# A change to a kernel

A Trainium2 kernel in raw Bass. Each change is traced through the code before it is run; then its result is given, and at the end why.

## The reference

~~~python
import numpy as np
import jax
import jax.numpy as jnp
def _softmax(x, axis=-1):
    return jax.nn.softmax(x, axis=axis)
def _gelu(x):
    return jax.nn.gelu(x, approximate=True)
def _silu(x):
    return jax.nn.silu(x)
def _sigmoid(x):
    return jax.nn.sigmoid(x)
def _layernorm(x, axis=-1, eps=1e-05):
    m = jnp.mean(x, axis=axis, keepdims=True)
    v = jnp.var(x, axis=axis, keepdims=True)
    return (x - m) / jnp.sqrt(v + eps)
def _scatter_add(tgt, idx, src, axis=0):
    return tgt.at[idx].add(src)
def _segment_sum(src, seg, n):
    return jax.ops.segment_sum(src, seg, n)
kernel_name = 'mk_gnn_preln_d1_gnn_r8_11b4d7'
def setup_inputs(seed: int=0):
    np.random.seed(seed)
    _w = jnp.asarray
    def _rec_inputs():
        import jax
        import jax.numpy as jnp
        _gk = jax.random.key(seed)
        x = -0.0003713 + 1 * jax.random.normal(jax.random.fold_in(_gk, 1), (12500, 128), jnp.float32)
        src = jax.random.randint(jax.random.fold_in(_gk, 2), (200000,), 0, 12500, jnp.int32)
        dst = jax.random.randint(jax.random.fold_in(_gk, 3), (200000,), 0, 12500, jnp.int32)
        _o = jnp.argsort(dst, stable=True)
        src = src[_o]
        dst = dst[_o]
        return (x, src, dst)
    x, src, dst = _rec_inputs()
    def _L0_gnn_setup():
        import jax, jax.numpy as jnp
        import numpy as np
        N_NODES, N_EDGES, D_FEAT = (12500, 62500, 128)
        key = jax.random.key(seed)
        k1, k2, k3, k4 = jax.random.split(key, 4)
        feat = jax.random.normal(k1, (N_NODES, D_FEAT), dtype=jnp.float32)
        W = jax.random.normal(k2, (D_FEAT, 2 * D_FEAT), dtype=jnp.float32) * 0.05
        b = jnp.zeros((D_FEAT,), dtype=jnp.float32)
        src = jax.random.randint(k3, (N_EDGES,), 0, N_NODES)
        dst = jax.random.randint(k4, (N_EDGES,), 0, N_NODES)
        return {'feat': feat, 'W': W, 'b': b, 'src': src, 'dst': dst}
    _L0_gnn_all = _L0_gnn_setup()
    _L0_gnn_in = {k: v for k, v in _L0_gnn_all.items() if k in ('W', 'b')}
    del _L0_gnn_all
    return {'x': x, 'src': src, 'dst': dst, 'L0_gnn_W': _L0_gnn_in['W'], 'L0_gnn_b': _L0_gnn_in['b']}
def reference(x, src, dst, L0_gnn_W, L0_gnn_b):
    import jax
    import jax.numpy as jnp
    def _L0_gnn_ref(feat, W, b, src, dst):
        import jax, jax.numpy as jnp
        import numpy as np
        N_NODES, N_EDGES, D_FEAT = (12500, 62500, 128)
        N = feat.shape[0]
        degs = jax.ops.segment_sum(jnp.ones(dst.shape, dtype=feat.dtype), dst, num_segments=N)
        norm = jnp.maximum(degs, 1.0) ** (-0.5)
        edge_in = jnp.concatenate([feat[dst], feat[src]], axis=-1)
        msg = edge_in @ W.T + b
        msg = (norm[src] * norm[dst])[:, None] * msg
        return jax.ops.segment_sum(msg, dst, num_segments=N)
    h = jnp.maximum(_layernorm(x, axis=-1), 0.0)
    x = x + _L0_gnn_ref(h, L0_gnn_W, L0_gnn_b, src, dst)
    return x
_drawn_inputs = setup_inputs
def setup_inputs(seed=0):
    import zlib
    import numpy as np
    out = dict(_drawn_inputs(seed))
    spreads = {'L0_gnn_b': (0.0, 0.1)}
    factors = {}
    for name, (base, spread) in spreads.items():
        noise = np.random.default_rng([zlib.crc32(name.encode()), seed]).standard_normal(out[name].shape)
        drawn = base * np.exp(spread * noise) if base else spread * noise
        out[name] = jnp.asarray(drawn.astype(out[name].dtype))
    for name, factor in factors.items():
        out[name] = (out[name] * factor).astype(out[name].dtype)
    return out
~~~

## The kernel

This version passes the check below. Parts that the changes do not touch are left out, as marked.

~~~python
import concourse.bass as bass
from concourse import mybir
from contextlib import ExitStack
def gnn_layer(nc, x, src, dst, W, b, out):
    f32, bf16, i32 = mybir.dt.float32, mybir.dt.bfloat16, mybir.dt.int32
    ALU = mybir.AluOpType
    ACT = mybir.ActivationFunctionType
    AX = mybir.AxisListType
    N, D = x.shape
    E = src.shape[0]
    P = 128
    TILES = -(-N // P)
    LAST_ROWS = N - (TILES - 1) * P
    SPC = 16
    STEP_E = SPC * P
    STEPS = -(-E // STEP_E)
    CH = STEPS * SPC
    REAL_CH = -(-E // P)
    LAST_CH = REAL_CH - (STEPS - 1) * SPC
    FULL_ROWS = E // STEP_E
    LIST_LOADS = 48 if FULL_ROWS >= 16 else 32
    TAIL_E = E - FULL_ROWS * STEP_E
    NPC = N * P // E
    GC = 8
    GROUPS = CH // GC
    WIN = P
    BACK = (WIN - NPC) // 2
    GW = WIN + NPC * (GC - 1)
    PAD = P // 2
    COLS = TILES * P + 2 * PAD
    ROW = D + 4
    EPS = 1e-5
    FAR = -32768.0
    BATCHES = 7
    PASSES = 7
    CUTS = [0] + [TILES // PASSES * (i + 1) - 1 for i in range(PASSES - 1)] + [TILES]
    ORDER = [6, 5, 0, 1, 2, 3, 4]
    EARLY = [6, 5]
    STAT_GROUPS = [(CUTS[5], CUTS[7]), (CUTS[0], CUTS[2]), (CUTS[2], CUTS[4]), (CUTS[4], CUTS[5])]
    DB, DA = 16, 12
    CB = 4
    PC = CH // PASSES
    PW = (PC // GC - 1) * 4 + DA
    HOT_PASSES = [(0, 2), (2, 4), (4, 6), (6, 7)]
    HPC = 2 * PC
    Q = COLS // DB
    ES = 6 if STEPS > 40 else 1
    EC, EG = ES * SPC, ES * SPC // GC
    ET = -(-((EG - 1) * NPC * GC - BACK + GW) // P)
    LATE = ES + EG + 2
    assert ET == ES + 1 and LATE + ET < STEPS - 1
    BOUNDS = [ES, ES + 1, ES + 2, ES + 3] + ([ES + EG - 1, ES + EG] if ES > 1 else []) + [ES + EG + 1, LATE, LATE + ET, STEPS - 1, STEPS]
    BOUNDS = sorted(set(BOUNDS))
    TQ = P // DB
    assert D == P and NPC == 8 and STEPS == TILES and TILES % PASSES == 0 and CH == PASSES * PC
    assert E % P == P // 2 and PAD % DB == 0
    assert PAD + TILES * P <= COLS and (GROUPS - 1) * NPC * GC + PAD - BACK + GW <= COLS
    row_of = lambda a, t, k: a[t * P:(t + k) * P, :].rearrange("(t p) d -> p t d", p=P)
    table = nc.dram_tensor("table", (TILES * P, ROW), f32, kind="Internal").ap()
    ctx = ExitStack()
    with ctx:
        sb = lambda name, shape, dt: ctx.enter_context(nc.sbuf_tensor(name, shape, dt))
        sem = lambda name: ctx.enter_context(nc.semaphore(name))
        banks = [ctx.enter_context(nc.psum_tensor(f"bank{i}", [P, 512], f32)) for i in range(8)]
        AG = sb("AG", [P, max(COLS, TILES * ROW)], f32)
        SR = sb("SR", [P, COLS], f32)
        EX = sb("EX", [P, EC * ROW], f32)
        xrows = AG[:, 0:TILES * ROW].rearrange("p (t r) -> p t r", r=ROW)
        xall, H = xrows[:, :, 0:D], xrows
        ER = EX[:, :].rearrange("p (j r) -> p j r", r=ROW)
        SP_ROW = 96
        GO = sb("GO", [P, SPC * (ROW + WIN)], f32)
        raw0 = EC * ROW - 3 * STEP_E
        FREE = raw0 // ROW
        src_raw, src_f, digits_raw = (EX[0:STEPS, raw0 + i * STEP_E:raw0 + (i + 1) * STEP_E] for i in range(3))
        dst_raw, dst_f = (GO[0:STEPS, i * STEP_E:(i + 1) * STEP_E] for i in range(2))
        dst_raw, src_raw = dst_raw.bitcast(i32), src_raw.bitcast(i32)
        b_raw = digits_raw[:, 0:STEP_E // 2].bitcast(bf16)
# ... lines 79 to 87 left out
        ident = sb("ident", [P, P], f32)
        w_in = sb("w_in", [P, 2 * D], f32)
        wT = sb("wT", [P, 2 * D], f32)
        brow = sb("brow", [1, D + 1], f32)
# ... lines 92 to 108 left out
        pick = sb("pick", [64, 2 * P - DB], f32)
        step_node = sb("step_node", [P, STEPS], f32)
        chunk_node = sb("chunk_node", [P, SPC], f32)
        row_i = sb("row_i", [64, 1], i32)
        counting = sb("counting", [P, Q + PW * (CB + 1)], f32)
        cnt = counting[0:64, 0:Q]
        part = counting[0:64, Q:Q + PW]
        own = counting[0:64, Q + PW:Q + PW * (CB + 1)].rearrange("p (q c) -> p q c", c=CB)
        deg_sb = sb("deg_sb", [P, P], f32)
        deg = sb("deg", [P, TILES], f32)
        root = sb("root", [P, TILES], f32)
        norm = sb("norm", [P, TILES], f32)
        idx = sb("idx", [P, SPC], i32)
        G = GO[:, 0:SPC * ROW].rearrange("p (j r) -> p j r", r=ROW)
        OH = GO[:, SPC * ROW:SPC * (ROW + WIN)].rearrange("p (j n) -> p j n", n=WIN)
        waste = GO[:, 0:CH // 2].bitcast(bf16)
        h_st = sb("h_st", [P, ROW], f32)
        x_st = sb("x_st", [P, D], f32)
        a_st = sb("a_st", [P, P], f32)
        s_st = sb("s_st", [1, P], f32)
        hT = sb("hT", [P, P], f32)
        t1 = sb("t1", [P, D], f32)
        o_st = sb("o_st", [P, D], f32)
        grel = sb("grel", [P, GC], f32)
        early_raw, early_f = a_st[0:EC, :].bitcast(i32), hT[0:EC, :]
        early_idx = sb("early_idx", [P, EC], i32)
        tile_i = x_st[:, 0:EC].bitcast(i32)
        tile_f = deg_sb[:, 0:EC]
        wide = first[:, 0:GC * P]
        at_place = wide.bitcast(f32)
        early_oh = counting[:, 0:GC * WIN].rearrange("p (j n) -> p j n", n=WIN)
        found = stats[:, :, :].rearrange("p t k -> p (t k)")[:, 0:GC // 2 * TILES].rearrange("p (j t) -> p j t", t=TILES)
        e_stats = sb("e_stats", [P, GC, 6], f32)
        e_mean2, e_dif, e_var, e_std, e_rstd, e_norm, e_scl, e_off = (
            sb(f"e_{name}", [P, GC], f32) for name in ("mean2", "dif", "var", "std", "rstd", "norm", "scl", "off"))
        scr = SR[:, :]
        digit_b = scr[:, 0:CH // 2].bitcast(bf16)
        digit_a = scr[:, CH // 2:CH].bitcast(bf16)
        hot_b = scr[:, CH:CH + DB * HPC // 2].bitcast(bf16).rearrange("p (m v c) -> p m v c", m=HPC // CB, c=CB)
        o0 = CH + DB * HPC // 2
        hot_a = scr[:, o0:o0 + DA * HPC // 2].bitcast(bf16).rearrange("p (m v c) -> p m v c", m=HPC // CB, c=CB)
        o0 += DA * HPC // 2
        b_i, a_i = (scr[0:STEPS, o0 + i * STEP_E:o0 + (i + 1) * STEP_E].bitcast(i32) for i in range(2))
        n_i, lo_i, hi_i = (scr[:, i * CH:(i + 1) * CH].bitcast(i32) for i in range(3))
        lo_f, hi_f = (scr[:, i * CH:(i + 1) * CH] for i in range(3, 5))
# ... lines 154 to 168 left out
        src_float = sem("src_float")
        w_turned = sem("w_turned")
        w_ready = sem("w_ready")
        dst_turned = sem("dst_turned")
# ... lines 173 to 224 left out
        e_hot = sem("e_hot")
        e_used = sem("e_used")
        e_added = sem("e_added")
        consts_float = sem("consts_float")
        root_ready = sem("root_ready")
        var_ready = sem("var_ready")
        std_ready = sem("std_ready")
        ln_ready = sem("ln_ready")
        table_done = sem("table_done")
        sums_clear = sem("sums_clear")
        idx_ready = sem("idx_ready")
        waited = sem("waited")
        landed = [sem(f"landed{i}") for i in range(SPC)]
        hot = sem("hot")
        chunk_used = sem("chunk_used")
        group_added = sem("group_added")
        h_loaded = sem("h_loaded")
        x_loaded = sem("x_loaded")
        h_turned = sem("h_turned")
        hT_ready = sem("hT_ready")
        staged = sem("staged")
        fin_mm = sem("fin_mm")
        t1_done = sem("t1_done")
        out_ready = sem("out_ready")
        stored = sem("stored")
        SUM_A, SUM_B, SUM_E, LOOK, TURN, SELF, FIN, NODES = banks
        agg_ps = [SUM_A, SUM_B, SUM_E]
        s_ps = [bank[:, 256:512] for bank in agg_ps]
        def wait_prior(eng, what, value):
            if not (isinstance(value, int) and value == 0):
                eng.wait_ge(what, value)
        def walk(eng, step):
            for a, b in zip(BOUNDS, BOUNDS[1:]):
                if b - a == 1:
                    step(a, a)
                else:
                    with eng.Fori(a, b) as i:
                        step(i, a)
        look_group = lambda i, a: i - ES if a < ES + EG else None
        sum_group = lambda i, a: i - ES - 1 if ES < a <= ES + EG else None
        add_group = lambda i, a: i - ES - 2 if ES + 2 <= a < LATE else None
        done_tile = lambda i, a: i - 2 if a - 2 >= ET else None
        late_tile = lambda i, a: i - LATE if LATE <= a < LATE + ET else None
        def order(i, a):
            if a < LATE:
                return i - 2 - ET
            return LATE - 2 - ET + 2 * (i - LATE) if a < LATE + ET else i - 2
        def next_order(i, a):
            return order(i, a) + (2 if late_tile(i, a) is not None else 1)
        def rows_of(t):
            return LAST_ROWS if isinstance(t, int) and t == TILES - 1 else P
        def flag_value(eng):
            eng.wait_ge(flag_ready, 1)
            return eng.value_load(flag_i[0:1, 0:1], min_val=0, max_val=1)
        block = ctx.enter_context(nc.Block())
        @block.sync
        def _(sp):
            def load_list(raw, lst, list_in, pads):
                k = FULL_ROWS // 16 * 16
                if k:
                    sp.dma_start(raw[0:k, :], lst[0:k * STEP_E].rearrange("(s e) -> s e", e=STEP_E)).then_inc(list_in, 16)
                sp.wait_ge(edge_pads, pads)
                sp.dma_start(raw[k:FULL_ROWS, :], lst[k * STEP_E:FULL_ROWS * STEP_E].rearrange("(s e) -> s e", e=STEP_E)).then_inc(list_in, 16)
                sp.dma_start(raw[FULL_ROWS:STEPS, 0:TAIL_E], lst[FULL_ROWS * STEP_E:E].rearrange("(s e) -> s e", s=1)).then_inc(list_in, 16)
            sp.dma_start(early_raw, src[0:EC * P].rearrange("(c e) -> c e", e=P)).then_inc(early_in, 16)
            load_list(dst_raw, dst, dst_in, 1)
            for i in ORDER:
                t0, t1 = CUTS[i], min(CUTS[i + 1], TILES - 1)
                sp.dma_start(xall[:, t0:t1, :], row_of(x, t0, t1 - t0)).then_inc(x_in[i], 16)
                if t1 == TILES - 1:
                    sp.wait_ge(consts, 2)
                    sp.dma_start(xall[0:LAST_ROWS, TILES - 1, :], x[(TILES - 1) * P:N, :]).then_inc(x_in[i], 16)
                if i == 6:
                    load_list(src_raw, src, src_in, 2)
            sp.dma_start(w_in[:, :], W).then_inc(w_loaded, 16)
            sp.dma_start(brow[0:1, 0:D], b.rearrange("(a d) -> a d", a=1)).then_inc(w_loaded, 16)
            for i, rows, n in ((0, act_rows, 1), (1, act_rows, 2), (2, act_rows, 3), (3, act_rows, 4),
                               (5, dve_rows, 1), (4, act_rows, 5), (6, dve_rows, 2)):
                sp.wait_ge(rows, n)
                sp.dma_start(row_of(table, CUTS[i], CUTS[i + 1] - CUTS[i]), H[:, CUTS[i]:CUTS[i + 1], :]).then_inc(table_done, 16)
            sp.wait_ge(table_done, 16 * BATCHES)
            quick = flag_value(sp)
            with sp.If(quick == 0):
                sp.dma_start(xall[:, 0:TILES - 1, :], row_of(x, 0, TILES - 1)).then_inc(x_again, 16)
                sp.dma_start(xall[0:LAST_ROWS, TILES - 1, :], x[(TILES - 1) * P:N, :]).then_inc(x_again, 16)
                sp.wait_ge(all_rows, 1)
                sp.dma_start(row_of(table, 0, TILES), H).then_inc(table_again, 16)
                sp.wait_ge(table_again, 16)
            def load_rows(t, n):
                r = rows_of(t)
                wait_prior(sp, h_turned, n)
                sp.dma_start(h_st[0:r, :], table[bass.ds(t * P, r), :]).then_inc(h_loaded, 16)
                wait_prior(sp, t1_done, n)
                sp.dma_start(x_st[0:r, :], x[bass.ds(t * P, r), :]).then_inc(x_loaded, 16)
            def store_rows(t, n):
                r = rows_of(t)
                sp.wait_ge(out_ready, n + 1)
                sp.dma_start(out[bass.ds(t * P, r), :], o_st[0:r, :]).then_inc(stored, 16)
            def step(i, a):
                t, late = done_tile(i, a), late_tile(i, a)
                if t is None:
                    return
                n = order(i, a)
                if late is not None:
                    load_rows(late, n + 1)
                    store_rows(t, n)
                    load_rows(i - 1, n + 2)
                    store_rows(late, n + 1)
                else:
                    load_rows(i - 1, n + 1)
                    store_rows(t, n)
            with sp.If(quick == 1):
                load_rows(ET, 0)
                walk(sp, step)
                load_rows(TILES - 1, TILES - 1)
                store_rows(TILES - 2, TILES - 2)
                store_rows(TILES - 1, TILES - 1)
            with sp.Else():
# ... lines 343 to 348 left out
                store_rows(TILES - 1, TILES - 1)
            sp.wait_ge(stored, 16 * TILES)
        @block.gpsimd
        def _(pool):
# ... lines 353 to 363 left out
            for c in range(EC):
# ... lines 365 to 368 left out
                pool.indirect_dma_start(ER[:, c, 0:D], None, x[:, :],
                                        bass.IndirectOffsetOnAxis(ap=early_idx[:, c:c + 1], axis=0)).then_inc(early_landed, 16)
            quick = flag_value(pool)
            pool.wait_ge(table_done, 16 * BATCHES)
            def gather(j):
                pool.indirect_dma_start(G[:, j, :], None, table[:, :],
                                        bass.IndirectOffsetOnAxis(ap=idx[:, j:j + 1], axis=0)).then_inc(landed[j], 16)
            with pool.If(quick == 1):
                def step(i, a):
                    for j in range(LAST_CH if a == STEPS - 1 else SPC):
                        if j % GC == 0:
                            pool.wait_ge(idx_ready, 2 * (i - ES) + j // GC + 1)
                            pool.sem_inc(waited)
                        if a > ES and j % 4 == 0:
                            pool.wait_ge(chunk_used, (i - ES - 1) * SPC + j + 4)
                            pool.sem_inc(waited)
                        gather(j)
# ... lines 386 to 399 left out
        def _(act):
# ... lines 401 to 406 left out
            for half in range(2):
                h = slice(half * STEP_E // 2, (half + 1) * STEP_E // 2)
                last = nc.scalar.activation(a_raw[:, h], a_i[:, h], ACT.Identity, bias=a_first[0:STEPS, half:half + 1])
            last.then_inc(digits_float, 1)
            for k in range(4):
# ... lines 412 to 420 left out
            def deviations(g):
                s = slice(*STAT_GROUPS[g])
                act.wait_ge(var_ready, g + 1)
                nc.scalar.activation(std[:, s], var[:, s], ACT.Sqrt).then_inc(std_ready, 1)
            def roots(i, n):
                s = slice(CUTS[i], CUTS[i + n])
                act.wait_ge(deg_ready, i + n)
                nc.scalar.activation(root[:, s], deg[:, s], ACT.Sqrt).then_inc(root_ready, 1)
            def normalize(i, scale, offset, ready):
                for t in range(CUTS[i], CUTS[i + 1]):
                    last = nc.scalar.activation(H[:, t, 0:D], xall[:, t, :], ACT.Relu,
                                                scale=scale[:, t:t + 1], bias=offset[:, t:t + 1])
                last.then_inc(ready, 1)
            deviations(0)
            for k in range(4):
                act.wait_ge(src_turned, k + 1)
                last = nc.scalar.copy(
                    srci[:, :].rearrange("p (s j) -> p j s", j=SPC)[:, 4 * k:4 * k + 4, :],
                    banks[k][:, 0:4 * STEPS].rearrange("p (j s) -> p j s", j=4))
            last.then_inc(src_ready, 1)
            act.wait_ge(rel_ready, 1)
# ... lines 442 to 459 left out
            normalize(3, scl, off, act_rows)
            act.wait_ge(w_turned, 1)
            nc.scalar.copy(wT[:, :], banks[6][:, 0:2 * D]).then_inc(w_ready, 1)
            roots(4, 2)
# ... lines 464 to 468 left out
            def hand_idx(i, half):
                nc.scalar.copy(idx[:, half * GC:(half + 1) * GC],
                               srci[:, bass.ds(i * SPC + half * GC, GC)]).then_inc(idx_ready, 1)
            def turned_h(t, n):
                r = rows_of(t)
                act.wait_ge(h_turned, n + 1)
                nc.scalar.copy(hT[:, 0:r], TURN[:, 0:r]).then_inc(hT_ready, 1)
            def stage(t, n, adds, added=group_added):
                act.wait_ge(added, adds)
                wait_prior(act, fin_mm, n)
                nc.scalar.copy(a_st[:, :], AG[:, bass.ds(t * P + PAD, P)])
                nc.scalar.copy(s_st[:, :], SR[SP_ROW:SP_ROW + 1, bass.ds(t * P + PAD, P)]).then_inc(staged, 1)
            with act.If(quick == 1):
                def load_wide(e):
                    act.dma_start(wide, src[bass.ds(e * GC * P, GC * P)].rearrange("(o e) -> o e", o=1)
                                  .broadcast_to([P, GC * P])).then_inc(wide_in, 16)
                def early_rows(e):
                    act.wait_ge(e_scl_ready, e + 1)
                    wait_prior(act, e_used, GC * e)
                    nc.scalar.copy(ER[:, 0:GC, D:D + 1].rearrange("p j o -> p (j o)"), e_norm[:, :])
                    for j in range(GC):
                        last = nc.scalar.activation(ER[:, j, 0:D], ER[:, bass.ds(GC * e + j, 1), 0:D].rearrange("p o d -> p (o d)"),
                                                    ACT.Relu, scale=e_scl[:, j:j + 1], bias=e_off[:, j:j + 1])
                    last.then_inc(e_rows, 1)
                def step(i, a):
                    e, late, ahead = look_group(i, a), late_tile(i, a), a < STEPS - 1
                    if done_tile(i, a) is not None:
                        turned_h(i - 2, order(i, a))
                    if late is not None:
                        turned_h(late, order(i, a) + 1)
                        stage(late, order(i, a) + 1, EG, e_added)
                    if sum_group(i, a) is not None:
                        early_rows(sum_group(i, a))
                    if ahead:
                        act.wait_ge(chunk_used, (i - ES) * SPC + GC)
                        hand_idx(i + 1, 0)
                    if e is not None:
                        act.wait_ge(e_var_ready, e + 1)
                        nc.scalar.activation(e_std[:, :], e_var[:, :], ACT.Sqrt).then_inc(e_std_ready, 1)
                    if a - 1 >= ET:
                        stage(i - 1, next_order(i, a), 2 * i + 1 - EG)
                    if ahead:
                        act.wait_ge(chunk_used, (i - ES + 1) * SPC)
                        hand_idx(i + 1, 1)
                    if a + 1 < ES + EG and e is not None:
                        act.wait_ge(looked_up, 2 * (e + 1))
                        load_wide(e + 1)
                load_wide(0)
                hand_idx(ES, 0)
                hand_idx(ES, 1)
                walk(act, step)
                turned_h(TILES - 2, TILES - 2)
                stage(TILES - 1, TILES - 1, GROUPS - EG)
                turned_h(TILES - 1, TILES - 1)
            with act.Else():
                act.wait_ge(all_norm, 1)
                nc.scalar.activation(root[:, :], deg[:, :], ACT.Sqrt).then_inc(all_norm, 1)
                act.wait_ge(all_scaled, 1)
                act.wait_ge(table_done, 16 * BATCHES)
                act.wait_ge(x_again, 32)
                with act.Fori(0, TILES) as t:
                    nc.scalar.activation(H[:, bass.ds(t, 1), 0:D].rearrange("p o d -> p (o d)"),
                                         xall[:, bass.ds(t, 1), :].rearrange("p o d -> p (o d)"), ACT.Relu,
                                         scale=scl[:, bass.ds(t, 1)], bias=off[:, bass.ds(t, 1)]).then_inc(tile_again, 1)
                act.wait_ge(tile_again, TILES)
                act.sem_inc(all_rows)
                with act.Fori(0, GROUPS) as g:
                    act.wait_ge(all_summed, g * TILES + 1)
                    nc.scalar.copy(idx[:, 0:GC], srci[:, bass.ds(g * GC, GC)]).then_inc(idx_ready, 1)
                stage(0, 0, GROUPS * TILES + 1, all_added)
                turned_h(0, 0)
                with act.Fori(1, TILES - 1) as t:
                    stage(t, t, GROUPS * TILES + 1, all_added)
                    turned_h(t, t)
                stage(TILES - 1, TILES - 1, GROUPS * TILES + 1, all_added)
                turned_h(TILES - 1, TILES - 1)
        @block.vector
        def _(dve):
            count = [0]
            def link(ins):
                count[0] += 1
                ins.then_inc(dve_step, 1)
                dve.wait_ge(dve_step, count[0])
            V = nc.vector
            tail = slice(FULL_ROWS // 32 * 32, STEPS)
            V.memset(dst_raw[tail, TAIL_E:STEP_E], N - 1).then_inc(edge_pads, 1)
            V.memset(src_raw[tail, TAIL_E:STEP_E], 0).then_inc(edge_pads, 1)
# ... lines 556 to 566 left out
            def statistics(i):
                dve.wait_ge(x_in[i], 16 if i < BATCHES - 1 else 32)
                for t in range(CUTS[i], CUTS[i + 1]):
                    last = V.bn_stats(stats[:, t, :], xall[:, t, :])
                return last
            def variances(i):
                s = slice(*STAT_GROUPS[i])
                V.tensor_tensor(mean2[:, s], stats[:, s, 1], stats[:, s, 4], ALU.add)
                V.tensor_tensor(dif[:, s], stats[:, s, 1], stats[:, s, 4], ALU.subtract)
                link(V.tensor_tensor(var[:, s], stats[:, s, 2], stats[:, s, 5], ALU.add))
                V.tensor_scalar(var[:, s], var[:, s], 1.0 / D, EPS, ALU.mult, ALU.add)
                link(V.scalar_tensor_tensor(out=dif[:, s], in0=dif[:, s], scalar=0.25, in1=dif[:, s],
                                            op0=ALU.mult, op1=ALU.mult))
                V.tensor_tensor(var[:, s], var[:, s], dif[:, s], ALU.add).then_inc(var_ready, 1)
            def scales(i):
                s = slice(*STAT_GROUPS[i])
                dve.wait_ge(std_ready, i + 1)
                link(V.reciprocal(rstd[:, s], std[:, s]))
                V.scalar_tensor_tensor(out=nmr[:, s], in0=mean2[:, s], scalar=-0.5, in1=rstd[:, s],
                                       op0=ALU.mult, op1=ALU.mult).then_inc(ln_ready, 1)
            def hot_digits(n):
                p0, p1 = HOT_PASSES[n]
                if n:
                    dve.wait_ge(counted, p0)
                cs = slice(p0 * PC, p1 * PC)
                m = (p1 - p0) * PC // CB
                for v in range(DB):
                    V.tensor_single_scalar(hot_b[:, 0:m, v, :], digit_b[:, cs].rearrange("p (m c) -> p m c", c=CB), float(v), ALU.is_equal)
                for v in range(DA):
                    last = V.tensor_single_scalar(hot_a[:, 0:m, v, :], digit_a[:, cs].rearrange("p (m c) -> p m c", c=CB), float(v), ALU.is_equal)
                last.then_inc(hot_ready, 1)
            def cut_pass(i):
                q0 = i * (PC // GC) * 4
                dve.wait_ge(counted, i + 1)
                link(V.tensor_tensor(own[:, :, :], banks[4 + i % 2][0:64, 0:PW * CB].rearrange("p (q c) -> p q c", c=CB),
                                     diag[:, :].unsqueeze(1).broadcast_to([64, PW, CB]), ALU.mult))
                link(V.tensor_reduce(part[:, :], own[:, :, :], AX.X, ALU.add))
                if i:
                    dve.wait_ge(cnt_added, i)
                V.tensor_tensor(cnt[:, q0:q0 + PW], cnt[:, q0:q0 + PW], part[:, :], ALU.add).then_inc(cnt_added, 1)
            def degrees(i):
                dve.wait_ge(deg_turned, i + 1)
                s = slice(CUTS[i], CUTS[i + 1])
                V.tensor_single_scalar(deg[:, s], banks[7][:, s], 1.0, ALU.max).then_inc(deg_ready, 1)
            def norms(i, n, count, rows=True):
                s = slice(CUTS[i], CUTS[i + n])
                dve.wait_ge(root_ready, count)
                link(V.reciprocal(norm[:, s], root[:, s]))
                if rows:
                    V.tensor_tensor(scl[:, s], rstd[:, s], norm[:, s], ALU.mult)
                    V.tensor_tensor(off[:, s], nmr[:, s], norm[:, s], ALU.mult)
                V.tensor_copy(H[:, s, D:ROW], norm[:, s].unsqueeze(2).broadcast_to([P, CUTS[i + n] - CUTS[i], ROW - D])
                              ).then_inc(scale_ready, 1)
            def scale_rows(i, n):
                s = slice(CUTS[i], CUTS[i + 1])
                dve.wait_ge(pre_ready, n)
                V.tensor_tensor(H[:, s, 0:D], H[:, s, 0:D], norm[:, s].unsqueeze(2).broadcast_to([P, CUTS[i + 1] - CUTS[i], D]),
                                ALU.mult).then_inc(dve_rows, 1)
# ... lines 625 to 638 left out
            link(V.tensor_tensor(first[:, :].rearrange("p (s j) -> p s j", j=SPC),
                                 step_node[:, :].unsqueeze(2).broadcast_to([P, STEPS, SPC]),
                                 chunk_node[:, :].unsqueeze(1).broadcast_to([P, STEPS, SPC]), ALU.add))
            rel_v = rel[:, :].rearrange("p (s j) -> p j s", j=SPC)
            first_v = first[:, :].rearrange("p (s j) -> p j s", j=SPC)
            for k in range(4):
                dve.wait_ge(dst_turned, k + 1)
                last = V.tensor_tensor(rel_v[:, 4 * k:4 * k + 4, :],
                                       banks[4 + k][:, 0:4 * STEPS].rearrange("p (j s) -> p j s", j=4),
                                       first_v[:, 4 * k:4 * k + 4, :], ALU.subtract)
            last.then_inc(rel_ready, 1)
# ... lines 650 to 700 left out
            with dve.If(quick == 0):
# ... lines 702 to 710 left out
                with dve.Fori(0, GROUPS) as g:
                    dve.wait_ge(all_counted, g + 1)
                    for j in range(GC):
                        V.tensor_scalar(hot_lo[:, j, :], nodes[:, :], lo_f[:, bass.ds(g * GC + j, 1)], None, ALU.is_equal)
                        last = V.tensor_scalar(hot_hi[:, j, :], nodes[:, :], hi_f[:, bass.ds(g * GC + j, 1)], None, ALU.is_equal)
                    last.then_inc(all_hot_ready, 1)
                dve.wait_ge(all_counted, GROUPS + 1)
                V.tensor_copy(deg_sb[0:TILES, :], banks[4][0:TILES, 0:P]).then_inc(rows_counted, 1)
                dve.wait_ge(deg_turned, PASSES + 1)
                V.tensor_single_scalar(deg[:, :], banks[7][:, 0:TILES], 1.0, ALU.max).then_inc(all_norm, 1)
                dve.wait_ge(all_norm, 2)
                V.reciprocal(norm[:, :], root[:, :]).then_inc(all_norm, 1)
                dve.wait_ge(all_norm, 3)
                dve.wait_ge(table_done, 16 * BATCHES)
                V.tensor_tensor(scl[:, :], rstd[:, :], norm[:, :], ALU.mult)
                V.tensor_tensor(off[:, :], nmr[:, :], norm[:, :], ALU.mult)
                V.tensor_copy(H[:, :, D:ROW], norm[:, :].unsqueeze(2).broadcast_to([P, TILES, ROW - D])).then_inc(all_scaled, 1)
            V.tensor_copy(NODES[:, 0:WIN], nodes[:, :]).then_inc(bank_nodes, 1)
            dve.wait_ge(bank_nodes, 1)
            def finish(t, n):
                r = rows_of(t)
                dve.wait_ge(fin_mm, n + 1)
                dve.wait_ge(x_loaded, 16 * (n + 1))
                V.scalar_tensor_tensor(out=t1[0:r, :], in0=SELF[0:r, 0:D], scalar=FIN[0:r, D:D + 1], in1=x_st[0:r, :],
                                       op0=ALU.mult, op1=ALU.add).then_inc(t1_done, 1)
                dve.wait_ge(t1_done, n + 1)
                wait_prior(dve, stored, 16 * n)
                V.scalar_tensor_tensor(out=o_st[0:r, :], in0=FIN[0:r, 0:D], scalar=norm[0:r, bass.ds(t, 1)],
                                       in1=t1[0:r, :], op0=ALU.mult, op1=ALU.add).then_inc(out_ready, 1)
            with dve.If(quick == 1):
                clear = EG * NPC * GC + PAD - BACK + GW - NPC * GC
                dve.wait_ge(table_done, 16 * BATCHES)
                V.memset(AG[:, 0:clear], 0.0)
                V.memset(SR[SP_ROW:SP_ROW + 1, 0:clear], 0.0).then_inc(sums_clear, 1)
                dve.wait_ge(sums_clear, 1)
                def hots(i, half, k, prior):
                    for j in range(half * GC, half * GC + k):
                        if prior and j % 4 == 0:
                            dve.wait_ge(chunk_used, (i - ES - 1) * SPC + j + 4)
                        V.tensor_scalar(OH[:, j, :], NODES[:, 0:WIN], rel[:, bass.ds(i * SPC + j, 1)], None,
                                        ALU.is_equal).then_inc(hot, 1)
                def add(g, half, k=GC, prior=True):
                    w = WIN + NPC * (k - 1)
                    at = g * (NPC * GC) + PAD - BACK
                    dve.wait_ge(chunk_used, (g - EG) * GC + k)
                    if prior:
                        dve.wait_ge(group_added, g - EG)
                    old = min(GW - NPC * GC, w)
                    for sums, ps in ((AG[:, :], agg_ps[half][:, :]),
                                     (SR[SP_ROW:SP_ROW + 1, :], s_ps[half][SP_ROW:SP_ROW + 1, :])):
                        last = V.tensor_tensor(sums[:, bass.ds(at, old)], sums[:, bass.ds(at, old)], ps[:, 0:old], ALU.add)
                        if w > old:
                            last = V.tensor_copy(sums[:, bass.ds(at + old, w - old)], ps[:, old:w])
                    last.then_inc(group_added, 1)
                LINKS = 7
                def mine(ins, e, c):
                    ins.then_inc(early_step, 1)
                    dve.wait_ge(early_step, e * LINKS + c)
                def early_places(e):
                    dve.wait_ge(wide_in, 16 * (e + 1))
                    mine(V.tensor_single_scalar(wide, wide, P - 1, ALU.bitwise_and), e, 1)
                    V.tensor_scalar(at_place, wide, place[:, 0:1], None, ALU.is_equal).then_inc(place_ready, 1)
                def early_variances(e):
                    for j in range(GC):
                        last = V.bn_stats(e_stats[:, j, :], ER[:, bass.ds(GC * e + j, 1), 0:D].rearrange("p o d -> p (o d)"))
                    mine(last, e, 2)
                    V.tensor_tensor(e_mean2[:, :], e_stats[:, :, 1], e_stats[:, :, 4], ALU.add)
                    V.tensor_tensor(e_dif[:, :], e_stats[:, :, 1], e_stats[:, :, 4], ALU.subtract)
                    mine(V.tensor_tensor(e_var[:, :], e_stats[:, :, 2], e_stats[:, :, 5], ALU.add), e, 3)
                    V.tensor_scalar(e_var[:, :], e_var[:, :], 1.0 / D, EPS, ALU.mult, ALU.add)
                    mine(V.scalar_tensor_tensor(out=e_dif[:, :], in0=e_dif[:, :], scalar=0.25, in1=e_dif[:, :],
                                                op0=ALU.mult, op1=ALU.mult), e, 4)
                    V.tensor_tensor(e_var[:, :], e_var[:, :], e_dif[:, :], ALU.add).then_inc(e_var_ready, 1)
                def early_norms(e, half):
                    dve.wait_ge(looked_up, 2 * e + half + 1)
                    for j in range(GC // 2):
                        last = V.scalar_tensor_tensor(out=found[:, j, :], in0=nodes[:, 0:TILES],
                                                      scalar=tile_f[:, bass.ds(GC * e + half * (GC // 2) + j, 1)],
                                                      in1=LOOK[:, j * TILES:(j + 1) * TILES], op0=ALU.is_equal, op1=ALU.mult)
                    last.then_inc(picked, 1)
                    dve.wait_ge(picked, 2 * e + half + 1)
                    if half == 0:
                        wait_prior(dve, e_rows, e)
                    mine(V.tensor_reduce(e_norm[:, half * (GC // 2):(half + 1) * (GC // 2)], found[:, :, :], AX.X, ALU.add),
                         e, 5 + half)
                def early_scales(e):
                    dve.wait_ge(e_std_ready, e + 1)
                    mine(V.reciprocal(e_rstd[:, :], e_std[:, :]), e, 7)
                    V.tensor_tensor(e_scl[:, :], e_rstd[:, :], e_norm[:, :], ALU.mult).then_inc(e_scaled, 1)
                    dve.wait_ge(e_scaled, e + 1)
                    V.scalar_tensor_tensor(out=e_off[:, :], in0=e_mean2[:, :], scalar=-0.5, in1=e_scl[:, :],
                                           op0=ALU.mult, op1=ALU.mult).then_inc(e_scl_ready, 1)
                def early_hots(e):
                    wait_prior(dve, e_used, GC * e)
                    V.tensor_tensor(early_oh[:, :, :], NODES[:, 0:WIN].unsqueeze(1).broadcast_to([P, GC, WIN]),
                                    rel[:, bass.ds(GC * e, GC)].unsqueeze(2).broadcast_to([P, GC, WIN]),
                                    ALU.is_equal).then_inc(e_hot, 1)
                def early_add(e):
                    at = e * (NPC * GC) + PAD - BACK
                    dve.wait_ge(e_used, GC * (e + 1))
                    dve.wait_ge(group_added, 2)
                    wait_prior(dve, e_added, e)
                    V.tensor_tensor(AG[:, bass.ds(at, GW)], AG[:, bass.ds(at, GW)], SUM_E[:, 0:GW], ALU.add)
                    V.tensor_tensor(SR[SP_ROW:SP_ROW + 1, bass.ds(at, GW)], SR[SP_ROW:SP_ROW + 1, bass.ds(at, GW)],
                                    s_ps[2][SP_ROW:SP_ROW + 1, 0:GW], ALU.add).then_inc(e_added, 1)
                def step(i, a):
                    k, prior = LAST_CH if a == STEPS - 1 else SPC, a > ES
                    e, late = look_group(i, a), late_tile(i, a)
                    hots(i, 0, min(k, GC), prior)
                    if prior:
                        add(2 * i - 1, 1, GC, True)
                    if add_group(i, a) is not None:
                        early_add(add_group(i, a))
                    if sum_group(i, a) is not None:
                        early_hots(sum_group(i, a))
                    if e is not None:
                        early_places(e)
                        if a == ES:
                            dve.wait_ge(early_landed, 16 * EC)
                        early_variances(e)
                    hots(i, 1, k - GC, prior)
                    if done_tile(i, a) is not None:
                        finish(i - 2, order(i, a))
                    if e is not None:
                        early_norms(e, 0)
                    if late is not None:
                        finish(late, order(i, a) + 1)
                    add(2 * i, 0, GC, prior)
                    if e is not None:
                        early_norms(e, 1)
                        early_scales(e)
# ... lines 842 to 874 left out
        def _(pe):
            T = nc.tensor
# ... lines 877 to 895 left out
            def count_passes(n):
                pe.wait_ge(hot_ready, n + 1)
                for i in range(*HOT_PASSES[n]):
                    m0 = (i - HOT_PASSES[n][0]) * PC // CB
                    for m in range(PC // CB):
                        q0 = (m * CB // GC) * 4
                        last = T.matmul(banks[4 + i % 2][0:64, q0 * CB:(q0 + DA) * CB],
                                        hot_b[:, m0 + m].rearrange("p v c -> p (v c)"),
                                        hot_a[:, m0 + m].rearrange("p v c -> p (v c)"),
                                        start=(m == 0), stop=(m == PC // CB - 1), skip_group_check=True)
                    last.then_inc(counted, 1)
            def turn_counts(i):
                t0, t1 = CUTS[i], CUTS[i + 1]
                pe.wait_ge(cnt_added, i + 1)
                if i:
                    pe.wait_ge(deg_ready, i)
                for a in range(TQ):
                    q0 = PAD // DB + t0 * TQ + a
                    last = T.matmul(banks[7][:, t0:t1], pick[:, P - DB - DB * a:2 * P - DB - DB * a],
                                    cnt[:, q0:q0 + (t1 - t0 - 1) * TQ + 1:TQ],
                                    start=(a == 0), stop=(a == TQ - 1), skip_group_check=True)
                last.then_inc(deg_turned, 1)
            pe.wait_ge(digits_ready, 1)
            pe.wait_ge(src_float, 1)
            for k in range(SPC):
                last = T.transpose(banks[k // 4][:, (k % 4) * STEPS:(k % 4 + 1) * STEPS],
                                   src_f[:, k * P:(k + 1) * P], ident[0:STEPS, 0:STEPS])
                if k % 4 == 3:
                    last.then_inc(src_turned, 1)
# ... lines 925 to 937 left out
            for k in range(2):
                last = T.transpose(banks[6][:, k * D:(k + 1) * D], w_in[:, k * D:(k + 1) * D], ident[:, :])
            last.then_inc(w_turned, 1)
            count_passes(3)
            turn_counts(6)
            quick = flag_value(pe)
            with pe.If(quick == 0):
                pe.sem_inc(all_counted)
                def count_group(g, start):
                    pe.wait_ge(all_hot_ready, g + 1)
                    for j in range(GC):
                        last = T.matmul(banks[4][:, 0:P], hot_hi[:, j, :], hot_lo[:, j, :],
                                        start=start and j == 0, stop=False, skip_group_check=True)
                    last.then_inc(all_counted, 1)
                count_group(0, True)
# ... lines 953 to 955 left out
                T.transpose(banks[7][:, 0:TILES], deg_sb[0:TILES, :], ident[0:TILES, 0:TILES]).then_inc(deg_turned, 1)
            def turn_tile(t, n):
                r = rows_of(t)
                pe.wait_ge(h_loaded, 16 * (n + 1))
                T.transpose(TURN[:, 0:r], h_st[0:r, 0:D], ident[0:r, 0:r]).then_inc(h_turned, 1)
            def finish_tile(t, n):
                r = rows_of(t)
                pe.wait_ge(hT_ready, n + 1)
                pe.wait_ge(staged, n + 1)
                wait_prior(pe, out_ready, n)
                T.matmul(SELF[0:r, 0:D], hT[:, 0:r], wT[:, 0:D], start=True, stop=True)
                T.matmul(FIN[0:r, 0:D + 1], s_st[0:1, 0:r], brow[0:1, :], start=True, stop=False, skip_group_check=True)
                T.matmul(FIN[0:r, 0:D], a_st[:, 0:r], wT[:, D:2 * D], start=False, stop=True,
                         skip_group_check=True).then_inc(fin_mm, 1)
            def sum_chunk(agg, s_out, j, start, stop, rows=G, onehot=OH):
                T.matmul(agg, rows[:, j, 0:D], onehot[:, j, :], start=start, stop=stop, skip_group_check=True)
                return T.matmul(s_out, rows[:, j, D - SP_ROW:D + 1], onehot[:, j, :], start=False, stop=stop, skip_group_check=True)
            pe.wait_ge(w_ready, 1)
            with pe.If(quick == 1):
                def look_up(e, half):
                    pe.wait_ge(place_ready, e + 1)
                    wait_prior(pe, picked, 2 * e + half)
                    for j in range(GC // 2):
                        c = half * (GC // 2) + j
                        last = T.matmul(LOOK[:, j * TILES:(j + 1) * TILES], at_place[:, c * P:(c + 1) * P], norm[:, :],
                                        start=(j == 0), stop=(j == GC // 2 - 1), skip_group_check=True)
                    last.then_inc(looked_up, 1)
                def early_sum(e, jj):
                    if jj == 0:
                        pe.wait_ge(e_rows, e + 1)
                        pe.wait_ge(e_hot, e + 1)
                        wait_prior(pe, e_added, e)
                    c0 = NPC * jj
                    sum_chunk(SUM_E[:, c0:c0 + WIN], s_ps[2][0:SP_ROW + 1, c0:c0 + WIN], jj, jj == 0, jj == GC - 1,
                              ER, early_oh).then_inc(e_used, 1)
                def step(i, a):
                    k = LAST_CH if a == STEPS - 1 else SPC
                    late, n = late_tile(i, a), order(i, a)
                    for j in range(k):
                        half, jj = j // GC, j % GC
                        if jj == 0 and a > ES:
                            pe.wait_ge(group_added, 2 * (i - ES) - 1 + half)
                        pe.wait_ge(landed[j], 16 * (i - ES + 1))
                        pe.wait_ge(hot, (i - ES) * SPC + j + 1)
                        c0 = NPC * jj
                        stop = jj == GC - 1 or j == k - 1
                        last = sum_chunk(agg_ps[half][:, c0:c0 + WIN],
                                         s_ps[half][0:SP_ROW + 1, c0:c0 + WIN], j, jj == 0, stop)
                        last.then_inc(chunk_used, 1)
                        if j == 0 and done_tile(i, a) is not None:
                            turn_tile(i - 2, n)
                        if j == 3 and done_tile(i, a) is not None:
                            finish_tile(i - 2, n)
                        if late is not None and j == 4:
                            turn_tile(late, n + 1)
                        if late is not None and j == 6:
                            finish_tile(late, n + 1)
                        if look_group(i, a) is not None and j in (5, 11):
                            look_up(look_group(i, a), j // GC)
                        if sum_group(i, a) is not None and j >= GC:
                            early_sum(sum_group(i, a), jj)
                walk(pe, step)
                for t in (TILES - 2, TILES - 1):
                    turn_tile(t, t)
                    finish_tile(t, t)
            with pe.Else():
                pe.sem_inc(all_summed)
                with pe.Fori(0, GROUPS) as g:
                    for j in range(GC):
                        pe.wait_ge(landed[j], 16 * (g + 1))
                    pe.sem_inc(waited)
                    with pe.Fori(0, TILES) as w:
                        visit = g * TILES + w
                        pe.wait_ge(all_added, visit + 1)
                        pe.wait_ge(all_hot, visit + 2)
                        for j in range(GC):
                            last = sum_chunk(SUM_A[:, 0:P], s_ps[0][0:SP_ROW + 1, 0:P], j, j == 0, j == GC - 1)
                        last.then_inc(all_summed, 1)
                turn_tile(0, 0)
                finish_tile(0, 0)
                with pe.Fori(1, TILES - 1) as t:
                    turn_tile(t, t)
                    finish_tile(t, t)
                turn_tile(TILES - 1, TILES - 1)
                finish_tile(TILES - 1, TILES - 1)
def kernel(x, src, dst, L0_gnn_W, L0_gnn_b):
    import numpy as np
# ... lines 1043 to 1046 left out
    for name, a in (("x", x), ("src", src), ("dst", dst), ("W", L0_gnn_W), ("b", L0_gnn_b)):
        a = np.ascontiguousarray(a)
        arrays[f"in_{name}"] = a
        args.append(nc.dram_tensor(f"in_{name}", a.shape, mybir.dt.from_np(a.dtype), kind="ExternalInput").ap())
    out = nc.dram_tensor("out_nodes", args[0].shape, mybir.dt.float32, kind="ExternalOutput").ap()
    gnn_layer(nc, *args, out)
    r = run_bass_kernel_spmd(nc, [arrays], core_ids=[0])
    return r.results[0]["out_nodes"]
~~~

## The check

Each version is built for the chip and then run in the instruction-level simulator with its race detector on. The run must end, and the outputs must be finite and agree with the reference within bounds. A version can fail by a data race, a semaphore race, a deadlock, NaN or inf, wrong values, a read of memory that it has not written, or a refusal by the build. The simulator fills memory that was never written with NaN and refuses most reads of bytes that still belong to an earlier tile.

## Change 1, to the kernel above

~~~diff
--- before.py
+++ after.py
@@ -130,6 +130,7 @@
         t1 = sb("t1", [P, D], f32)
         o_st = sb("o_st", [P, D], f32)
         grel = sb("grel", [P, GC], f32)
+        x_last, o_last = w_in[:, 0:D], w_in[:, D:2 * D]
         early_raw, early_f = a_st[0:EC, :].bitcast(i32), hT[0:EC, :]
         early_idx = sb("early_idx", [P, EC], i32)
         tile_i = x_st[:, 0:EC].bitcast(i32)
@@ -240,6 +241,7 @@
         group_added = sem("group_added")
         h_loaded = sem("h_loaded")
         x_loaded = sem("x_loaded")
+        x_last_in = sem("x_last_in")
         h_turned = sem("h_turned")
         hT_ready = sem("hT_ready")
         staged = sem("staged")
@@ -271,8 +273,9 @@
             return LATE - 2 - ET + 2 * (i - LATE) if a < LATE + ET else i - 2
         def next_order(i, a):
             return order(i, a) + (2 if late_tile(i, a) is not None else 1)
+        is_last = lambda t: isinstance(t, int) and t == TILES - 1
         def rows_of(t):
-            return LAST_ROWS if isinstance(t, int) and t == TILES - 1 else P
+            return LAST_ROWS if is_last(t) else P
         def flag_value(eng):
             eng.wait_ge(flag_ready, 1)
             return eng.value_load(flag_i[0:1, 0:1], min_val=0, max_val=1)
@@ -314,12 +317,16 @@
                 r = rows_of(t)
                 wait_prior(sp, h_turned, n)
                 sp.dma_start(h_st[0:r, :], table[bass.ds(t * P, r), :]).then_inc(h_loaded, 16)
-                wait_prior(sp, t1_done, n)
-                sp.dma_start(x_st[0:r, :], x[bass.ds(t * P, r), :]).then_inc(x_loaded, 16)
+                if is_last(t):
+                    sp.wait_ge(w_turned, 1)
+                else:
+                    wait_prior(sp, t1_done, n)
+                sp.dma_start((x_last if is_last(t) else x_st)[0:r, :], x[bass.ds(t * P, r), :]).then_inc(
+                    x_last_in if is_last(t) else x_loaded, 16)
             def store_rows(t, n):
                 r = rows_of(t)
                 sp.wait_ge(out_ready, n + 1)
-                sp.dma_start(out[bass.ds(t * P, r), :], o_st[0:r, :]).then_inc(stored, 16)
+                sp.dma_start(out[bass.ds(t * P, r), :], (o_last if is_last(t) else o_st)[0:r, :]).then_inc(stored, 16)
             def step(i, a):
                 t, late = done_tile(i, a), late_tile(i, a)
                 if t is None:
@@ -505,6 +512,8 @@
                     if e is not None:
                         act.wait_ge(e_var_ready, e + 1)
                         nc.scalar.activation(e_std[:, :], e_var[:, :], ACT.Sqrt).then_inc(e_std_ready, 1)
+                    if a == STEPS - 1:
+                        turned_h(TILES - 2, TILES - 2)
                     if a - 1 >= ET:
                         stage(i - 1, next_order(i, a), 2 * i + 1 - EG)
                     if ahead:
@@ -517,9 +526,8 @@
                 hand_idx(ES, 0)
                 hand_idx(ES, 1)
                 walk(act, step)
-                turned_h(TILES - 2, TILES - 2)
+                turned_h(TILES - 1, TILES - 1)
                 stage(TILES - 1, TILES - 1, GROUPS - EG)
-                turned_h(TILES - 1, TILES - 1)
             with act.Else():
                 act.wait_ge(all_norm, 1)
                 nc.scalar.activation(root[:, :], deg[:, :], ACT.Sqrt).then_inc(all_norm, 1)
@@ -729,13 +737,18 @@
             dve.wait_ge(bank_nodes, 1)
             def finish(t, n):
                 r = rows_of(t)
+                x_t, o_t = (x_last, o_last) if is_last(t) else (x_st, o_st)
                 dve.wait_ge(fin_mm, n + 1)
-                dve.wait_ge(x_loaded, 16 * (n + 1))
-                V.scalar_tensor_tensor(out=t1[0:r, :], in0=SELF[0:r, 0:D], scalar=FIN[0:r, D:D + 1], in1=x_st[0:r, :],
+                if is_last(t):
+                    dve.wait_ge(x_last_in, 16)
+                else:
+                    dve.wait_ge(x_loaded, 16 * (n + 1))
+                V.scalar_tensor_tensor(out=t1[0:r, :], in0=SELF[0:r, 0:D], scalar=FIN[0:r, D:D + 1], in1=x_t[0:r, :],
                                        op0=ALU.mult, op1=ALU.add).then_inc(t1_done, 1)
                 dve.wait_ge(t1_done, n + 1)
-                wait_prior(dve, stored, 16 * n)
-                V.scalar_tensor_tensor(out=o_st[0:r, :], in0=FIN[0:r, 0:D], scalar=norm[0:r, bass.ds(t, 1)],
+                if not is_last(t):
+                    wait_prior(dve, stored, 16 * n)
+                V.scalar_tensor_tensor(out=o_t[0:r, :], in0=FIN[0:r, 0:D], scalar=norm[0:r, bass.ds(t, 1)],
                                        in1=t1[0:r, :], op0=ALU.mult, op1=ALU.add).then_inc(out_ready, 1)
             with dve.If(quick == 1):
                 clear = EG * NPC * GC + PAD - BACK + GW - NPC * GC
@@ -1010,14 +1023,16 @@
                             turn_tile(late, n + 1)
                         if late is not None and j == 6:
                             finish_tile(late, n + 1)
+                        if a == STEPS - 1 and j == k - 2:
+                            turn_tile(TILES - 2, TILES - 2)
                         if look_group(i, a) is not None and j in (5, 11):
                             look_up(look_group(i, a), j // GC)
                         if sum_group(i, a) is not None and j >= GC:
                             early_sum(sum_group(i, a), jj)
                 walk(pe, step)
-                for t in (TILES - 2, TILES - 1):
-                    turn_tile(t, t)
-                    finish_tile(t, t)
+                finish_tile(TILES - 2, TILES - 2)
+                turn_tile(TILES - 1, TILES - 1)
+                finish_tile(TILES - 1, TILES - 1)
             with pe.Else():
                 pe.sem_inc(all_summed)
                 with pe.Fori(0, GROUPS) as g:
~~~

### Trace

1. The diff, hunk by hunk.
- `x_last, o_last = w_in[:, 0:D], w_in[:, D:2 * D]`: two [128,128] f32 views over the weight staging buffer.
- `x_last_in`: one new semaphore.
- `is_last`: the test factored out of `rows_of`.
- `load_rows`/`store_rows`: the last tile uses `x_last`/`o_last`, waits `w_turned` in place of `t1_done`, and increments `x_last_in`.
- ACT step: at `a == STEPS - 1`, `turned_h(TILES - 2)` comes before `stage`.
- ACT tail: `turned_h(TILES - 1)` comes before `stage(TILES - 1)`.
- DVE `finish`: last-tile operands and the `x_last_in` wait; the `stored` wait is dropped for that tile.
- PE: `turn_tile(TILES - 2)` moves into the last step at `j == k - 2`; the tail is unrolled.

2. Numbers. N=12500, so TILES=98 and LAST_ROWS=84. STEPS=98, REAL_CH=1563, LAST_CH=11. ES=6, EG=12, ET=7, LATE=20, GROUPS=196. BOUNDS end with 27, 97, 98. `order` gives 0 at i=9, 11 at i=20 (late tile 12), 23 at i=26 (late tile 24), 25 at i=27, and 95 at i=97. Tiles 96 and 97 follow with n=96 and 97. `is_last` needs a Python int equal to 97. In the walk, the integer step i=97 loads tile 96, so only the tail calls are special.

3. Are the bytes of `w_in` free when reused? The writer is the load of W. The printed readers are the two transposes into banks[6], closed by `last.then_inc(w_turned, 1)`. SP runs `sp.wait_ge(w_turned, 1)` before the `x_last` DMA. The increment sits on the second transpose, and the Trainium skill's PSUM page says matmuls start and complete in program order, so both reads are over. DVE writes `o_last` only after `fin_mm` 98, much later on the same PE queue. `x_last` and `o_last` are disjoint columns. The 84 rows read are the 84 rows loaded, and likewise for the store. Any alias of `w_in` would be in left-out lines; none is printed.

4. Semaphores of the x loads. `x_loaded` receives tiles with n=0..96, and `finish` with n ≤ 96 waits 16(n+1), at most 1552, exactly what is supplied. Tile 97 uses `x_last_in` with one DMA of 16 and one wait of 16. The removed `t1_done` wait protected `x_st`, which this load no longer writes. `w_turned` gets a single increment, so a second waiter creates no ambiguity.

5. PE last step, k=11. j=0: `turn_tile(95,95)`. j=3: `finish_tile(95,95)`. j=9: `turn_tile(96,96)`. Could the last overwrite TURN while ACT still reads tile 95? `finish_tile(95)` waits `hT_ready` 96, which the ACT copy of TURN signals, and j=3 precedes j=9. Closed. `turn_tile(97)` follows `finish_tile(96)`, which waits `hT_ready` 97. TURN is also a different bank from the sum banks, so the open group in SUM_B keeps its written bits.

6. `turn_tile(96)` waits `h_loaded` 1552. SP at i=97 issues that load after `h_turned` 96, given by j=0 of the same PE step. SP's earlier work, `store_rows(94,94)`, needs `out_ready` 95, from DVE's step 96. No edge points to PE beyond j=9.

7. Does ACT now overwrite hT too early? Formerly `turned_h(96)` followed `stage(96,96,...)`, whose `fin_mm` 96 wait covered hT. Now it follows only `h_turned` 97. That increment comes from the j=9 transpose, issued after all three matmuls of `finish_tile(95)` on the in-order PE, so the SELF matmul has finished reading hT. The late steps at i=20..26 have the same shape: the late turn at j=4 follows the finish at j=3, and ACT copies before any new `fin_mm` wait. For tile 97, `h_turned` 98 follows `finish_tile(96)` likewise.

8. Does the earlier ACT wait make a cycle? In step 97 `ahead` is false, so ACT owes no index hand-off; both halves for 97 were handed in step 96. PE to j=9 needs `group_added` 182 (add of group 193), `hot`, `landed`, and for j=3 `staged` 96 from step 96. DVE does hots half 0, add(193), hots half 1, then finish(95), which needs `fin_mm` 96 from j=3. None of these waits on `staged` 97. ACT then stages tile 96 after `group_added` 2*97+1-12=183, which is add(194), and `fin_mm` 96. PE's `finish_tile(96)` finds `hT_ready` 97, `staged` 97 and `out_ready` 96.

9. Tail. SP: load h for 97 after `h_turned` 97, load `x_last`, then store 96 after `out_ready` 97. PE: finish 96, turn 97, finish 97. ACT: `turned_h(97)` needs `h_turned` 98, which depends on `staged` 97, already given. Then `stage(97)` waits `group_added` 184 and `fin_mm` 97, protecting `a_st` and `s_st`. PE finishes with `hT_ready` 98, `staged` 98, `out_ready` 97. No cycle. DVE's own tail is partly left out; neither order of add(195) and finish(96) depends on the moved ACT work in a loop.

10. DVE WAR on t1: `finish(97)` writes t1 while `finish(96)`'s second instruction may read it? `fin_mm` 98 comes from `finish_tile(97)`, which waits `out_ready` 97, signalled by that very instruction. The same wait protects FIN and SELF.

11. `stored`: finish(96) waits 1536, and store 96 cannot have been issued then. With the wait for 97 dropped, stores 96 and 97 may be in flight together on one semaphore. The skill's DMA page warns that partial counts from two such DMAs can mix. The only later wait is `sp.wait_ge(stored, 16 * TILES)`, 1568, the full total, which needs every increment. Stores read `o_st` and `o_last` separately and write disjoint rows of `out`.

12. Could one count admit two increments elsewhere? `h_loaded` 1552: load 97 is issued only after `h_turned` 97, beyond that wait. `hT_ready` 97: the 98th follows `h_turned` 98, after the wait. `h_turned` 96 on ACT: the 97th needs `hT_ready` 96 through finish_tile(95). All single-valued.

13. Operands: `x_last` is SBUF at partition 0, as `x_st` was; the DVE input count and dtype are unchanged. No SBUF is added. The fallback branch uses the same helpers; its SP and DVE lines are partly left out, but `store_rows(TILES - 1, TILES - 1)` is printed with an int, and its PE and ACT orders are unchanged.

14. Weighing: no fault was found. The riskiest new access is the ACT write of hT ahead of `stage`, closed by PE order and `act.wait_ge(h_turned, n + 1)`. Next is the reuse of `w_in`, closed by `sp.wait_ge(w_turned, 1)`. The remaining doubt is a hidden alias or reader of `w_in`. The forecast is a pass.

Verdict before the run: it passes the check (chance of passing: 90 in 100).

### Result

The version passed the check.

## Why change 1 passed

A near version failed with a semaphore race:

~~~text
SemaphoreRace: DVE (I-3946) waits for semaphore $206 x_loaded >= 1552, which can be met by SP (I-256) (incremented it to 1552) and also by SP (I-262) (incremented it to 1568): on hardware the wait may pass after either.
~~~

From that version to this one:

~~~diff
--- before.py
+++ after.py
@@ -242,4 +242,5 @@
         h_loaded = sem("h_loaded")
         x_loaded = sem("x_loaded")
+        x_last_in = sem("x_last_in")
         h_turned = sem("h_turned")
         hT_ready = sem("hT_ready")
@@ -321,5 +322,6 @@
                 else:
                     wait_prior(sp, t1_done, n)
-                sp.dma_start((x_last if is_last(t) else x_st)[0:r, :], x[bass.ds(t * P, r), :]).then_inc(x_loaded, 16)
+                sp.dma_start((x_last if is_last(t) else x_st)[0:r, :], x[bass.ds(t * P, r), :]).then_inc(
+                    x_last_in if is_last(t) else x_loaded, 16)
             def store_rows(t, n):
                 r = rows_of(t)
@@ -738,5 +740,8 @@
                 x_t, o_t = (x_last, o_last) if is_last(t) else (x_st, o_st)
                 dve.wait_ge(fin_mm, n + 1)
-                dve.wait_ge(x_loaded, 16 * (n + 1))
+                if is_last(t):
+                    dve.wait_ge(x_last_in, 16)
+                else:
+                    dve.wait_ge(x_loaded, 16 * (n + 1))
                 V.scalar_tensor_tensor(out=t1[0:r, :], in0=SELF[0:r, 0:D], scalar=FIN[0:r, D:D + 1], in1=x_t[0:r, :],
                                        op0=ALU.mult, op1=ALU.add).then_inc(t1_done, 1)
~~~

The easiest thing to break is the count on the x loads. The last tile's x load now has `sp.wait_ge(w_turned, 1)` in place of its `t1_done` wait; neither the `h_turned` wait of its h load nor SP's earlier wait for `out_ready` 96, both ahead of it on SP, shows that DVE has reached `finish` for tile 96. It can therefore be issued before DVE's first `finish` instruction for tile 96 has passed its wait, which is 16 × 97 = 1552. When both loads increment `x_loaded`, 1552 can also be met on the way to 16 × 98 = 1568.

The near version's message says exactly this: I-3946 waits for 1552, met by I-256 (to 1552) or I-262 (to 1568). By their counts, the 97th and 98th increments of 16, these are the x loads of tiles 96 and 97.

The rule comes from the message: a wait on a count of DMA completions must not be meetable by the increment of another DMA that is ordered neither after the wait nor after the increments that the wait counts. The Trainium skill's DMA page gives the chip reason. Two DMAs in flight on one semaphore can fill the count together before the earlier one has landed. That would leave part of `x_st` stale on a chip (not run).

This version keeps the counts apart with `x_last_in if is_last(t) else x_loaded` and `dve.wait_ge(x_last_in, 16)`. Before the change, `wait_prior(sp, t1_done, n)` with n = 97 held the last load until tile 96 had been consumed.

The final stores share `stored` safely, because the only wait after both are issued is the full total, 16 × 98 = 1568. The bytes of `w_in` are released by `w_turned`, and `hT` by PE order before `h_turned` 97.

The trace in hindsight. The forecast was right. Step 4 decided it: `x_loaded` carries 97 loads up to 1552, and `x_last_in` one load of 16. It did not spell out that a shared count would be met twice once the `t1_done` wait is gone.

Step 2 is false in "11 at i=20 (late tile 12)" and "(late tile 24)". `late_tile` is i - LATE, so the tiles are 0 and 6; 12 and 24 are their positions n.

Step 12's "All single-valued" leaves out SP's wait for `out_ready` 97. With the `stored` wait dropped, DVE can take that count to 98 before SP has passed. This is harmless: DVE's 97th increment always comes first, since PE waits for it before `fin_mm` 98, and tile 97 writes `o_last`, not `o_st`.

Step 9 rested partly on left-out DVE lines for the tail, step 13 on left-out fallback lines, and step 3 on no alias of `w_in` in unseen lines. The pass settles these for the simulated run's path and the build; the branch that the flag did not select is not run, and the chip is not run.

To carry over. When a DMA is moved ahead of a wait that used to keep it apart from an earlier DMA on the same semaphore, check every wait on that semaphore for a second increment that can now meet it and is ordered neither after the wait nor after the increments that it counts; where there is one, giving the freed load its own semaphore, as here, cures it.
